# A change to a kernel

A Trainium2 kernel in Tile for eight cores. Each change is traced through the code before it is run; then its result is given, and at the end why.

## The kernel

This version passes the check below.

~~~python
import ml_dtypes
import numpy as np
from concourse import mybir
BF = mybir.dt.bfloat16
F32 = mybir.dt.float32
ALU = mybir.AluOpType
ACT = mybir.ActivationFunctionType
X = mybir.AxisListType.X
E, CAP, D, DFF = 16, 32, 128, 256
NEG = -1e30
SCALE = float(1.0 / np.sqrt(8.0))
def input_shard_spec():
    ax = ("core_a", "core_b", "hbm")
    return {"x": (ax, None, None), "ctx_1024": (ax, None, None)}
def kernel(tc, ins, outs):
    nc = tc.nc
    out = outs[0]
    p = np.arange(128)
    ident = np.eye(128, dtype=np.float32)
    m_self = np.where(p[None, :] <= p[:, None], 0.0, NEG)
    m_cross = np.where(p[None, :] < p[:, None], 0.0, NEG)
    m_cross[0, 0] = 0.0
    iota = np.tile(np.arange(1, CAP + 1), E)[None, :].repeat(128, 0)
    rep = np.zeros((128, 512))
    rep[np.arange(512) // CAP, np.arange(512)] = 1.0
    cbf = np.concatenate([ident, m_self, m_cross, iota, rep], 1).astype(ml_dtypes.bfloat16)
    cf32 = np.concatenate([ident, (p % CAP + 1)[:, None], np.ones((128, 128)), np.full((128, 1), -0.5)], 1).astype(np.float32)
    cbf_d = nc.inline_tensor(cbf, name="cbf_tab")
    cf_d = nc.inline_tensor(cf32, name="cf_tab")
    from contextlib import ExitStack
    with ExitStack() as st:
        cp = st.enter_context(tc.tile_pool(name="consts", bufs=1))
        wk = st.enter_context(tc.tile_pool(name="work", bufs=2))
        psS = st.enter_context(tc.psum_pool(name="psS", bufs=2))
        psM = st.enter_context(tc.psum_pool(name="psM", bufs=4))
        def misc(dt, shape):
            return psM.tile(shape, dt, name="ps_misc", tag="m")
        xt = cp.tile([128, 2, 128], F32, name="xt")
        xb = cp.tile([128, 2, 128], BF, name="xb")
        nc.sync.dma_start(out=xb[:], in_=ins["x"].rearrange("b s d -> s b d"))
        cb = cp.tile([128, 3 * 128 + 1024], BF, name="cb")
        nc.scalar.dma_start(out=cb[:], in_=cbf_d[:, :])
        wn = cp.tile([128, 8, 128], BF, name="wn")
        names = ["L0_attn_Wq", "L0_attn_Wk", "L0_attn_Wv", "L0_attn_Wo",
                 "L0_xattn_Wq", "L0_xattn_Wk", "L0_xattn_Wv", "L0_xattn_Wo"]
        for i, n in enumerate(names):
            eng = nc.sync if i % 2 == 0 else nc.scalar
            eng.dma_start(out=wn[:, i, :], in_=ins[n][:, :])
        ctxb = cp.tile([128, 2, 128], BF, name="ctxb")
        nc.sync.dma_start(out=ctxb[:], in_=ins["ctx_1024"].rearrange("b s d -> s b d"))
        bias = cp.tile([128, 4, 128], BF, name="bias")
        for i, n in enumerate(["L0_attn_bv", "L0_attn_bo", "L0_xattn_bv", "L0_xattn_bo"]):
            nc.gpsimd.dma_start(out=bias[:, i, :], in_=ins[n][:].unsqueeze(0).partition_broadcast(128) if False else ins[n][:].partition_broadcast(128))
        bqn = cp.tile([128, 16], BF, name="bqn")
        bqp = cp.tile([128, 4], F32, name="bqp")
        bqb = cp.tile([128, 4], BF, name="bqb")
        nc.vector.memset(bqb[:], 0.0)
        for g in range(4):
            nc.gpsimd.dma_start(
                out=bqb[32 * g:32 * g + 8, :],
                in_=ins["L0_attn_bq"][:].rearrange("(s g j) -> g j s", s=4, g=4, j=8)[g],
                allow_slow_non_contiguous=True)
        nc.vector.tensor_copy(bqp[:], bqb[:])
        cf = cp.tile([128, 258], F32, name="cf")
        nc.sync.dma_start(out=cf[:], in_=cf_d[:, :])
        rw = cp.tile([128, 144], BF, name="rw")
        nc.scalar.dma_start(out=rw[:, 0:128], in_=ins["L0_ffn_router_w1"][:, :])
        nc.scalar.dma_start(out=rw[:, 128:144], in_=ins["L0_ffn_router_w2"][:, :])
        w1 = cp.tile([128, E, DFF], BF, name="w1")
        w2 = cp.tile([128, E, DFF], BF, name="w2")
        w3 = cp.tile([128, E, 2, D], BF, name="w3")
        for h in range(2):
            es = slice(8 * h, 8 * h + 8)
            nc.sync.dma_start(out=w1[:, es, :], in_=ins["L0_ffn_w1"][es].rearrange("e d f -> d e f"))
            nc.sync.dma_start(out=w2[:, es, :], in_=ins["L0_ffn_w2"][es].rearrange("e d f -> d e f"))
            nc.sync.dma_start(out=w3[:, es, :, :], in_=ins["L0_ffn_w3"][es].rearrange("e (p k) d -> p e k d", k=2))
        ib = cb[:, 0:128]
        maskA = [cb[:, 128:256], cb[:, 256:384]]
        iota_t = cb[:, 384:896].rearrange("p (e c) -> p e c", e=E)
        rep_t = cb[0:16, 896:1408]
        idf = cf[:, 0:128]
        ccol = cf[:, 128:129]
        onesf = cf[0:16, 129:257]
        nc.vector.tensor_copy(xt[:], xb[:])
        rw1f = cp.tile([128, 128], F32, name="rw1f")
        rw2f = cp.tile([128, 16], F32, name="rw2f")
        nc.gpsimd.tensor_copy(rw1f[:], rw[:, 0:128])
        nc.gpsimd.tensor_scalar(rw2f[:], rw[:, 128:144], 0.5, None, ALU.mult)
        wqk = cp.tile([128, 2, 2, 16, 32], BF, name="wqk")
        wvo = cp.tile([128, 2, 2, 128], BF, name="wvo")
        nc.gpsimd.memset(wqk[:], 0.0)
        for a in range(2):
            pw = misc(BF, [128, 4, 128])
            for i in range(4):
                nc.tensor.transpose(pw[:, i, :], wn[:, 4 * a + i, :], ib)
            nc.vector.tensor_copy(wqk[:, a, :, :, 0:8], pw[:, 0:2, :].rearrange("p w (h j) -> p w h j", h=16))
            nc.scalar.copy(wvo[:, a, :, :], pw[:, 2:4, :])
        def lhsT_qk(a, w, s):
            return wqk[:, a, w, 4 * s:4 * s + 4, :].rearrange("p h j -> p (h j)")
        def ident_b4():
            return ib.unsqueeze(1).to_broadcast([128, 4, 128])
        def layernorm(src, dsts, b):
            stt = wk.tile([128, 6], F32, name="bnst")
            mv = wk.tile([128, 2], F32, name="bnmv")
            rs = wk.tile([128, 1], F32, name="bnrs")
            nc.vector.bn_stats(stt[:], src)
            nc.vector.bn_aggr(mv[:], stt[:])
            ve = wk.tile([128, 1], F32, name="bnve")
            nc.vector.tensor_scalar(ve[:], mv[:, 1:2], 1e-5, None, ALU.add)
            nc.gpsimd.tensor_tensor(rs[:], ve[:], cf[:, 257:258], ALU.pow)
            for d in dsts:
                nc.vector.tensor_scalar(d, src, mv[:, 0:1], rs[:], ALU.subtract, ALU.mult)
        def transpose_to(dst, src, idn, dt, eng):
            pt = misc(dt, [128, 128])
            nc.tensor.transpose(pt[:], src, idn)
            if eng == "v":
                nc.vector.tensor_copy(dst, pt[:])
            else:
                nc.scalar.copy(dst, pt[:])
        def project_q(a, b, hT, which):
            pq = misc(F32, [128, 4, 128])
            for s in range(4):
                nc.tensor.matmul(pq[:, s, :], lhsT_qk(a, which, s), hT, start=True, stop=True)
            dst = wk.tile([128, 4, 128], BF, name=f"qk{which}")
            if which == 0 and a == 0:
                nc.vector.tensor_tensor(dst[:], pq[:], bqp[:].unsqueeze(2).to_broadcast([128, 4, 128]), ALU.add)
            else:
                nc.scalar.copy(dst[:], pq[:])
            return dst
        def project_v(a, b, srcT):
            pv = misc(F32, [128, 128])
            nc.tensor.matmul(pv[:], ib, bias[:, 2 * a, :], start=True, stop=False)
            nc.tensor.matmul(pv[:], srcT, wvo[:, a, 0, :], start=False, stop=True)
            va = wk.tile([128, 16, 9], BF, name="vaug")
            nc.gpsimd.memset(va[:, :, 8:9], 1.0)
            nc.scalar.copy(va[:, :, 0:8], pv[:].rearrange("p (h j) -> p h j", h=16))
            return va
        def attention(a, b, qT, kT, va, resid, dst):
            mk = maskA[a]
            po = misc(F32, [128, 16, 9])
            for hf in range(2):
                sq = psS.tile([128, 2, 4, 128], F32, name="sq", tag="S")
                st_ = psS.tile([128, 2, 4, 128], F32, name="st", tag="S")
                nm = wk.tile([128, 2, 4], BF, name="negm")
                for g2 in range(2):
                    nc.tensor.matmul(sq[:, g2], ib, mk.unsqueeze(1).to_broadcast([128, 4, 128]), start=True, stop=False)
                for s in range(4):
                    for g2 in range(2):
                        r = slice(32 * (2 * hf + g2), 32 * (2 * hf + g2) + 8)
                        nc.tensor.matmul(sq[:, g2, s], qT[r, s, :], kT[r, s, :], start=False, stop=(s == 3))
                nc.vector.tensor_reduce(nm[:], sq[:], X, ALU.max, negate=True)
                for g2 in range(2):
                    nc.tensor.matmul(st_[:, g2], mk, ident_b4(), start=True, stop=False)
                for s in range(4):
                    for g2 in range(2):
                        r = slice(32 * (2 * hf + g2), 32 * (2 * hf + g2) + 8)
                        nc.tensor.matmul(st_[:, g2, s], kT[r, s, :], qT[r, s, :], start=False, stop=False)
                for g2 in range(2):
                    for s in range(4):
                        nc.tensor.matmul(st_[:, g2, s], nm[:, g2, s:s + 1].to_broadcast([128, 128]), ib, start=False, stop=(s == 3))
                pe = wk.tile([128, 2, 4, 128], BF, name="pexp")
                nc.scalar.activation(pe[:], st_[:], ACT.Exp, scale=SCALE)
                for g2 in range(2):
                    for s in range(4):
                        h = 4 * s + 2 * hf + g2
                        nc.tensor.matmul(po[:, h, :], pe[:, g2, s, :], va[:, h, :], start=True, stop=True)
            rz = wk.tile([128, 16], F32, name="rz")
            ob = wk.tile([128, 16, 8], BF, name="ob")
            nc.vector.reciprocal(rz[:], po[:, :, 8:9].rearrange("p h o -> p (h o)"))
            nc.vector.tensor_tensor(ob[:], po[:, :, 0:8], rz[:].unsqueeze(2).to_broadcast([128, 16, 8]), ALU.mult)
            oT = wk.tile([128, 128], BF, name="oT")
            transpose_to(oT[:], ob[:].rearrange("p h j -> p (h j)"), ib, BF, "s")
            pr = misc(F32, [128, 128])
            nc.tensor.matmul(pr[:], ib, bias[:, 2 * a + 1, :], start=True, stop=False)
            nc.tensor.matmul(pr[:], oT[:], wvo[:, a, 1, :], start=False, stop=True)
            nc.vector.tensor_tensor(dst, pr[:], resid, ALU.add)
        def self_attn(b):
            h = wk.tile([128, 128], BF, name="h1")
            layernorm(xt[:, b, :], [h[:]], b)
            hT = wk.tile([128, 128], BF, name="h1T")
            transpose_to(hT[:], h[:], ib, BF, "s")
            q = project_q(0, b, hT[:], 0)
            k = project_q(0, b, hT[:], 1)
            v = project_v(0, b, hT[:])
            x1 = wk.tile([128, 128], F32, name="x1")
            attention(0, b, q, k, v, xt[:, b, :], x1[:])
            return x1
        def ctx_kv(b):
            cT = wk.tile([128, 128], BF, name="cT")
            transpose_to(cT[:], ctxb[:, b, :], ib, BF, "s")
            return project_q(1, b, cT[:], 1), project_v(1, b, cT[:])
        def cross_attn(b, x1, k, v):
            h = wk.tile([128, 128], BF, name="h2")
            layernorm(x1[:], [h[:]], b)
            hT = wk.tile([128, 128], BF, name="h2T")
            transpose_to(hT[:], h[:], ib, BF, "s")
            q = project_q(1, b, hT[:], 0)
            x2 = wk.tile([128, 128], F32, name="x2")
            attention(1, b, q, k, v, x1[:], x2[:])
            return x2
        def moe(b, x2):
            hf = wk.tile([128, 128], F32, name="h3f")
            hb = wk.tile([128, 128], BF, name="h3b")
            layernorm(x2[:], [hf[:], hb[:]], b)
            hT = wk.tile([128, 128], F32, name="h3T")
            transpose_to(hT[:], hf[:], idf, F32, "s")
            pr = misc(F32, [128, 128])
            nc.tensor.matmul(pr[:], rw1f[:], hT[:], start=True, stop=True)
            th = wk.tile([128, 128], F32, name="rth")
            nc.scalar.activation(th[:], pr[:], ACT.Tanh, scale=0.5)
            sT = wk.tile([128, 128], F32, name="rsT")
            nc.vector.scalar_tensor_tensor(sT[:], th[:], 1.0, pr[:], ALU.add, ALU.mult)
            pl = misc(F32, [16, 128])
            nc.tensor.matmul(pl[:], rw2f[:], sT[:], start=True, stop=True)
            l0 = wk.tile([16, 128], F32, name="l0")
            nc.scalar.copy(l0[:], pl[:])
            mx = wk.tile([16, 32], F32, name="mx")
            cur = pl
            for r in range(4):
                nc.vector.max(mx[:, 8 * r:8 * r + 8], cur[:])
                if r < 3:
                    nxt = wk.tile([16, 128], F32, name=f"mr{r}")
                    nc.vector.match_replace(nxt[:], mx[:, 8 * r:8 * r + 8], cur[:], -3.0e38)
                    cur = nxt
            nmax = wk.tile([16, 1], F32, name="nmax")
            nc.vector.tensor_scalar(nmax[:], mx[:, 0:1], -1.0, None, ALU.mult)
            ex = wk.tile([16, 128], F32, name="ex")
            zs = wk.tile([16, 2], F32, name="zs")
            nc.scalar.activation(ex[:], l0[:], ACT.Exp, bias=nmax[:], accum_out=zs[:, 0:1])
            mkT = wk.tile([16, 128], F32, name="mkT")
            nc.vector.tensor_scalar(mkT[:], l0[:], mx[:, 31:32], None, ALU.is_ge)
            ps_ = wk.tile([16, 128], F32, name="posS")
            nc.vector.tensor_tensor_scan(ps_[:], onesf, mkT[:], 0.0, ALU.mult, ALU.add)
            pm = wk.tile([16, 128], BF, name="posM")
            nc.vector.tensor_tensor(pm[:], ps_[:], mkT[:], ALU.mult)
            pp = misc(BF, [128, 16])
            nc.tensor.transpose(pp[:], pm[:], ib[0:16, 0:16])
            pos = wk.tile([128, 16], F32, name="pos")
            nc.vector.tensor_copy(pos[:], pp[:])
            sel = wk.tile([128, E, CAP], BF, name="sel")
            nc.vector.tensor_tensor(sel[:], iota_t, pos[:].unsqueeze(2).to_broadcast([128, E, CAP]), ALU.is_equal)
            pg = misc(F32, [128, 512])
            nc.tensor.matmul(pg[:], hb[:], sel[:].rearrange("p e c -> p (e c)"), start=True, stop=True)
            hg = wk.tile([128, 512], BF, name="hg")
            nc.scalar.copy(hg[:], pg[:])
            em = wk.tile([16, 128], F32, name="em")
            nc.vector.scalar_tensor_tensor(em[:], l0[:], mx[:, 31:32], ex[:], ALU.is_ge, ALU.mult, accum_out=zs[:, 1:2])
            dn = wk.tile([16, 1], F32, name="dn")
            nc.vector.scalar_tensor_tensor(dn[:], zs[:, 0:1], 1e-9, zs[:, 1:2], ALU.mult, ALU.add)
            nc.vector.reciprocal(dn[:], dn[:])
            wt = wk.tile([16, 128], BF, name="wt")
            nc.vector.tensor_scalar(wt[:], em[:], dn[:], 0.5, ALU.mult, ALU.mult)
            prr = misc(F32, [128, 4, 128])
            prw = misc(F32, [128, 4, 128])
            for g in range(4):
                nc.tensor.matmul(prr[:, g], rep_t[:, 128 * g:128 * g + 128], pm[:], start=True, stop=True)
                nc.tensor.matmul(prw[:, g], rep_t[:, 128 * g:128 * g + 128], wt[:], start=True, stop=True)
            wrs = wk.tile([128, 4, 128], BF, name="wrs")
            nc.scalar.copy(wrs[:], prw[:])
            selw = wk.tile([128, 4, 128], BF, name="selw")
            nc.vector.scalar_tensor_tensor(selw[:], prr[:], ccol, wrs[:], ALU.is_equal, ALU.mult)
            gp = psS.tile([128, E, 2, CAP], F32, name="gp", tag="S")
            vp = psS.tile([128, E, 2, CAP], F32, name="vp", tag="S")
            gv = wk.tile([128, E, 2, CAP], BF, name="gv")
            gth = wk.tile([128, 2, 512], F32, name="gth")
            gt1 = wk.tile([128, 2, 512], F32, name="gt1")
            eo = misc(F32, [128, 4, 128])
            for hh in range(2):
                for e in range(8 * hh, 8 * hh + 8):
                    for w, dstp in ((w1, gp), (w2, vp)):
                        for k in range(2):
                            nc.tensor.matmul(dstp[:, e, k, :], w[:, e, k::2], hg[:, 32 * e:32 * e + 32], start=True, stop=True)
                es = slice(8 * hh, 8 * hh + 8)
                gsl = gp[:, es].rearrange("p e k c -> p (e k c)")
                vsl = vp[:, es].rearrange("p e k c -> p (e k c)")
                nc.scalar.activation(gth[:, hh], gsl, ACT.Tanh, scale=0.5)
                nc.vector.scalar_tensor_tensor(gt1[:, hh], gth[:, hh], 1.0, gsl, ALU.add, ALU.mult)
                nc.vector.tensor_tensor(gv[:, es].rearrange("p e k c -> p (e k c)"), gt1[:, hh], vsl, ALU.mult)
                for e in range(8 * hh, 8 * hh + 8):
                    r = slice(32 * (e % 4), 32 * (e % 4) + 32)
                    for k in range(2):
                        nc.tensor.matmul(eo[r, e // 4, :], gv[:, e, k, :], w3[:, e, k, :], start=(k == 0), stop=(k == 1))
            eos = wk.tile([128, 4, 128], BF, name="eos")
            nc.scalar.copy(eos[:], eo[:])
            pc = misc(F32, [128, 128])
            for g in range(4):
                nc.tensor.matmul(pc[:], selw[:, g, :], eos[:, g, :], start=(g == 0), stop=(g == 3))
            return pc
        every = [cp.tile([128, 8, 128], BF, name=f"every{b}") for b in range(2)]
        x1s, x2s = {}, {}
        for b in range(2):
            x1s[b] = self_attn(b)
        kv = [ctx_kv(b) for b in range(2)]
        for b in range(2):
            x2s[b] = cross_attn(b, x1s[b], *kv[b])
        for b in range(2):
            pc = moe(b, x2s[b])
            y = wk.tile([128, 128], BF, name="y")
            nc.vector.tensor_tensor(y[:], pc[:], x2s[b][:], ALU.add)
            with tc.collective(replica_groups=[list(range(8))], shared_outs=[every[b][:]], sems=1) as cc:
                (recv,) = cc.sems
                cc.remote_dma_broadcast_einops(every[b][:], y[:], remote_sem=recv, repeat="R p f -> S p R f")
                cc.wait_inc(recv, 16, acquire=[every[b][:]])
            nc.sync.dma_start(out=out.rearrange("(r b) s d -> b s r d", b=2)[b], in_=every[b][:])
~~~

## The check

Each version is built for the chip and then run in the instruction-level simulator with its race detector on. The run must end, and the outputs must be finite and agree with the reference within bounds. A version can fail by a data race, a semaphore race, a deadlock, NaN or inf, wrong values, a read of memory that it has not written, or a refusal by the build. The simulator fills memory that was never written with NaN and refuses most reads of bytes that still belong to an earlier tile. Tile gives a tile its slot at its first write; tiles of one tag take their slots in the order in which the code first writes them, while other ready work may be reordered; a deadlock over slots is found when the kernel is built.

## Change 1, to the kernel above

~~~diff
--- before.py
+++ after.py
@@ -20,13 +20,14 @@
     m_self = np.where(p[None, :] <= p[:, None], 0.0, NEG)
     m_cross = np.where(p[None, :] < p[:, None], 0.0, NEG)
     m_cross[0, 0] = 0.0
+    mrow = (p % 32 == 8).astype(np.float32)
     iota = np.tile(np.arange(1, CAP + 1), E)[None, :].repeat(128, 0)
     rep = np.zeros((128, 512))
     rep[np.arange(512) // CAP, np.arange(512)] = 1.0
-    cbf = np.concatenate([ident, m_self, m_cross, iota, rep], 1).astype(ml_dtypes.bfloat16)
-    cf32 = np.concatenate([ident, (p % CAP + 1)[:, None], np.ones((128, 128)), np.full((128, 1), -0.5)], 1).astype(np.float32)
-    cbf_d = nc.inline_tensor(cbf, name="cbf_tab")
-    cf_d = nc.inline_tensor(cf32, name="cf_tab")
+    bft = lambda *t: np.concatenate(t, 1).astype(ml_dtypes.bfloat16)
+    id_d = nc.inline_tensor(bft(ident), name="ident_tab")
+    mk_d = nc.inline_tensor(bft(m_self, m_cross, mrow[:, None], np.zeros((128, 1))), name="mask_tab")
+    cb_d = nc.inline_tensor(bft(iota, rep, (p % CAP + 1)[:, None], np.zeros((128, 1))), name="route_tab")
     from contextlib import ExitStack
     with ExitStack() as st:
         cp = st.enter_context(tc.tile_pool(name="consts", bufs=1))
@@ -35,70 +36,101 @@
         psM = st.enter_context(tc.psum_pool(name="psM", bufs=4))
         def misc(dt, shape):
             return psM.tile(shape, dt, name="ps_misc", tag="m")
-        xt = cp.tile([128, 2, 128], F32, name="xt")
         xb = cp.tile([128, 2, 128], BF, name="xb")
-        nc.sync.dma_start(out=xb[:], in_=ins["x"].rearrange("b s d -> s b d"))
-        cb = cp.tile([128, 3 * 128 + 1024], BF, name="cb")
-        nc.scalar.dma_start(out=cb[:], in_=cbf_d[:, :])
+        idt = cp.tile([128, 128], BF, name="idt")
+        mkt = cp.tile([128, 258], BF, name="mkt")
         wn = cp.tile([128, 8, 128], BF, name="wn")
-        names = ["L0_attn_Wq", "L0_attn_Wk", "L0_attn_Wv", "L0_attn_Wo",
-                 "L0_xattn_Wq", "L0_xattn_Wk", "L0_xattn_Wv", "L0_xattn_Wo"]
-        for i, n in enumerate(names):
-            eng = nc.sync if i % 2 == 0 else nc.scalar
-            eng.dma_start(out=wn[:, i, :], in_=ins[n][:, :])
         ctxb = cp.tile([128, 2, 128], BF, name="ctxb")
-        nc.sync.dma_start(out=ctxb[:], in_=ins["ctx_1024"].rearrange("b s d -> s b d"))
-        bias = cp.tile([128, 4, 128], BF, name="bias")
-        for i, n in enumerate(["L0_attn_bv", "L0_attn_bo", "L0_xattn_bv", "L0_xattn_bo"]):
-            nc.gpsimd.dma_start(out=bias[:, i, :], in_=ins[n][:].unsqueeze(0).partition_broadcast(128) if False else ins[n][:].partition_broadcast(128))
-        bqn = cp.tile([128, 16], BF, name="bqn")
-        bqp = cp.tile([128, 4], F32, name="bqp")
-        bqb = cp.tile([128, 4], BF, name="bqb")
-        nc.vector.memset(bqb[:], 0.0)
-        for g in range(4):
-            nc.gpsimd.dma_start(
-                out=bqb[32 * g:32 * g + 8, :],
-                in_=ins["L0_attn_bq"][:].rearrange("(s g j) -> g j s", s=4, g=4, j=8)[g],
-                allow_slow_non_contiguous=True)
-        nc.vector.tensor_copy(bqp[:], bqb[:])
-        cf = cp.tile([128, 258], F32, name="cf")
-        nc.sync.dma_start(out=cf[:], in_=cf_d[:, :])
+        brow = cp.tile([1, 4, 128], BF, name="brow")
+        bvc = cp.tile([128, 2], BF, name="bvc")
         rw = cp.tile([128, 144], BF, name="rw")
-        nc.scalar.dma_start(out=rw[:, 0:128], in_=ins["L0_ffn_router_w1"][:, :])
-        nc.scalar.dma_start(out=rw[:, 128:144], in_=ins["L0_ffn_router_w2"][:, :])
+        cb = cp.tile([128, 1026], BF, name="cb")
         w1 = cp.tile([128, E, DFF], BF, name="w1")
         w2 = cp.tile([128, E, DFF], BF, name="w2")
         w3 = cp.tile([128, E, 2, D], BF, name="w3")
+        wqk = cp.tile([128, 2, 2, 16, 32], BF, name="wqk")
+        wvo = cp.tile([128, 2, 2, 128], BF, name="wvo")
+        brp = cp.tile([1, 2, 16, 32], BF, name="brp")
+        mhalf = cp.tile([128, 1], F32, name="mhalf")
+        one1 = cp.tile([1, 128], BF, name="one1")
+        onesf = cp.tile([16, 128], F32, name="onesf")
+        wnames = ["L0_attn_Wq", "L0_attn_Wk", "L0_attn_Wv", "L0_attn_Wo",
+                  "L0_xattn_Wq", "L0_xattn_Wk", "L0_xattn_Wv", "L0_xattn_Wo"]
+        def ldw(eng, i):
+            eng.dma_start(out=wn[:, i, :], in_=ins[wnames[i]][:, :])
+        addk = cp.tile([128, 4], F32, name="addk")
+        mrow_t = cp.tile([128, 1], F32, name="mrow")
+        negm = [cp.tile([128, 4, 4, 32], BF, name=f"negm{b}") for b in range(2)]
+        nc.sync.dma_start(out=xb[:], in_=ins["x"].rearrange("b s d -> s b d"))
+        nc.scalar.dma_start(out=idt[:], in_=id_d[:, :])
+        ldw(nc.gpsimd, 0)
+        ldw(nc.sync, 1)
+        ldw(nc.scalar, 2)
+        nc.gpsimd.dma_start(out=mkt[:], in_=mk_d[:, :])
+        nc.gpsimd.dma_start(out=brow[:, 0, :], in_=ins["L0_attn_bq"][:].unsqueeze(0))
+        nc.sync.dma_start(out=brow[:, 1, :], in_=ins["L0_attn_bk"][:].unsqueeze(0))
+        ldw(nc.sync, 3)
+        ldw(nc.sync, 5)
+        nc.sync.dma_start(out=ctxb[:], in_=ins["ctx_1024"].rearrange("b s d -> s b d"))
+        ldw(nc.sync, 6)
+        ldw(nc.sync, 4)
+        ldw(nc.sync, 7)
+        nc.gpsimd.dma_start(out=bvc[:, 0:1], in_=ins["L0_attn_bv"][:].unsqueeze(1), allow_slow_non_contiguous=True)
+        nc.gpsimd.dma_start(out=brow[:, 2, :], in_=ins["L0_attn_bo"][:].unsqueeze(0))
+        nc.sync.dma_start(out=bvc[:, 1:2], in_=ins["L0_xattn_bv"][:].unsqueeze(1), allow_slow_non_contiguous=True)
+        nc.sync.dma_start(out=brow[:, 3, :], in_=ins["L0_xattn_bo"][:].unsqueeze(0))
+        nc.sync.dma_start(out=rw[:, 0:128], in_=ins["L0_ffn_router_w1"][:, :])
+        nc.sync.dma_start(out=rw[:, 128:144], in_=ins["L0_ffn_router_w2"][:, :])
+        nc.sync.dma_start(out=cb[:], in_=cb_d[:, :])
         for h in range(2):
             es = slice(8 * h, 8 * h + 8)
             nc.sync.dma_start(out=w1[:, es, :], in_=ins["L0_ffn_w1"][es].rearrange("e d f -> d e f"))
             nc.sync.dma_start(out=w2[:, es, :], in_=ins["L0_ffn_w2"][es].rearrange("e d f -> d e f"))
             nc.sync.dma_start(out=w3[:, es, :, :], in_=ins["L0_ffn_w3"][es].rearrange("e (p k) d -> p e k d", k=2))
-        ib = cb[:, 0:128]
-        maskA = [cb[:, 128:256], cb[:, 256:384]]
-        iota_t = cb[:, 384:896].rearrange("p (e c) -> p e c", e=E)
-        rep_t = cb[0:16, 896:1408]
-        idf = cf[:, 0:128]
-        ccol = cf[:, 128:129]
-        onesf = cf[0:16, 129:257]
-        nc.vector.tensor_copy(xt[:], xb[:])
+        nc.vector.memset(mhalf[:], -0.5)
+        nc.vector.memset(wqk[:, 0], 0.0)
+        nc.vector.memset(brp[:], 0.0)
+        nc.vector.memset(one1[:], 1.0)
+        nc.gpsimd.memset(negm[0][:], 0.0)
+        nc.gpsimd.memset(negm[1][:], 0.0)
+        ib = idt[:]
+        iota_t = cb[:, 0:512].rearrange("p (e c) -> p e c", e=E)
+        rep_t = cb[0:16, 512:1024]
+        idf_t = cp.tile([128, 128], F32, name="idf")
+        ccol_t = cp.tile([128, 1], F32, name="ccol")
+        idf, ccol = idf_t[:], ccol_t[:]
+        onesf = onesf[:]
         rw1f = cp.tile([128, 128], F32, name="rw1f")
         rw2f = cp.tile([128, 16], F32, name="rw2f")
-        nc.gpsimd.tensor_copy(rw1f[:], rw[:, 0:128])
-        nc.gpsimd.tensor_scalar(rw2f[:], rw[:, 128:144], 0.5, None, ALU.mult)
-        wqk = cp.tile([128, 2, 2, 16, 32], BF, name="wqk")
-        wvo = cp.tile([128, 2, 2, 128], BF, name="wvo")
-        nc.gpsimd.memset(wqk[:], 0.0)
-        for a in range(2):
+        def prep_weights(a):
             pw = misc(BF, [128, 4, 128])
             for i in range(4):
                 nc.tensor.transpose(pw[:, i, :], wn[:, 4 * a + i, :], ib)
             nc.vector.tensor_copy(wqk[:, a, :, :, 0:8], pw[:, 0:2, :].rearrange("p w (h j) -> p w h j", h=16))
             nc.scalar.copy(wvo[:, a, :, :], pw[:, 2:4, :])
+        bo_t = [cp.tile([128, 128], F32, name=f"bo{a}") for a in range(2)]
+        def prep_qk_bias():
+            nc.vector.tensor_copy(brp[:, :, :, 0:8], brow[:, 0:2, :].rearrange("p w (h j) -> p w h j", h=16))
+            nc.vector.tensor_copy(mrow_t[:], mkt[:, 256:257])
+            pb = misc(F32, [128, 4])
+            for s in range(4):
+                nc.tensor.matmul(pb[:, s:s + 1], brp_s(1, s), one1[:, 0:1], start=True, stop=True)
+            nc.vector.tensor_scalar(addk[:], pb[:], mrow_t[:], None, ALU.add)
+        def brp_s(w, s):
+            return brp[:, w, 4 * s:4 * s + 4, :].rearrange("p h j -> p (h j)")
+        def prep_out_bias(a):
+            pb = misc(F32, [128, 128])
+            nc.tensor.matmul(pb[:], bvc[:, a:a + 1].to_broadcast([128, 128]), wvo[:, a, 1, :], start=True, stop=False)
+            nc.tensor.matmul(pb[:], one1[:], brow[:, 2 + a, :], start=False, stop=True)
+            nc.scalar.copy(bo_t[a][:], pb[:])
+        def prep_router():
+            nc.gpsimd.memset(onesf, 1.0)
+            nc.gpsimd.tensor_copy(idf, ib)
+            nc.gpsimd.tensor_copy(ccol, cb[:, 1024:1025])
+            nc.gpsimd.tensor_copy(rw1f[:], rw[:, 0:128])
+            nc.gpsimd.tensor_scalar(rw2f[:], rw[:, 128:144], 0.5, None, ALU.mult)
         def lhsT_qk(a, w, s):
             return wqk[:, a, w, 4 * s:4 * s + 4, :].rearrange("p h j -> p (h j)")
-        def ident_b4():
-            return ib.unsqueeze(1).to_broadcast([128, 4, 128])
         def layernorm(src, dsts, b):
             stt = wk.tile([128, 6], F32, name="bnst")
             mv = wk.tile([128, 2], F32, name="bnmv")
@@ -107,7 +139,7 @@
             nc.vector.bn_aggr(mv[:], stt[:])
             ve = wk.tile([128, 1], F32, name="bnve")
             nc.vector.tensor_scalar(ve[:], mv[:, 1:2], 1e-5, None, ALU.add)
-            nc.gpsimd.tensor_tensor(rs[:], ve[:], cf[:, 257:258], ALU.pow)
+            nc.gpsimd.tensor_tensor(rs[:], ve[:], mhalf[:], ALU.pow)
             for d in dsts:
                 nc.vector.tensor_scalar(d, src, mv[:, 0:1], rs[:], ALU.subtract, ALU.mult)
         def transpose_to(dst, src, idn, dt, eng):
@@ -117,49 +149,66 @@
                 nc.vector.tensor_copy(dst, pt[:])
             else:
                 nc.scalar.copy(dst, pt[:])
-        def project_q(a, b, hT, which):
+        def project_q(a, hT):
             pq = misc(F32, [128, 4, 128])
             for s in range(4):
-                nc.tensor.matmul(pq[:, s, :], lhsT_qk(a, which, s), hT, start=True, stop=True)
-            dst = wk.tile([128, 4, 128], BF, name=f"qk{which}")
-            if which == 0 and a == 0:
-                nc.vector.tensor_tensor(dst[:], pq[:], bqp[:].unsqueeze(2).to_broadcast([128, 4, 128]), ALU.add)
+                nc.tensor.matmul(pq[:, s, :], lhsT_qk(a, 0, s), hT, start=(s == 0), stop=(s == 3 and a == 1))
+                if a == 0:
+                    nc.tensor.matmul(pq[:, s, :], brp_s(0, s), one1[:], start=False, stop=(s == 3))
+            qT = wk.tile([128, 4, 128], BF, name="qT")
+            nc.scalar.copy(qT[:], pq[:])
+            return pq, qT
+        def project_k(a, hT):
+            pk = misc(F32, [128, 4, 128])
+            for s in range(4):
+                nc.tensor.matmul(pk[:, s, :], lhsT_qk(a, 1, s), hT, start=True, stop=True)
+            kT = wk.tile([128, 4, 128], BF, name="kT")
+            if a == 0:
+                nc.vector.tensor_tensor(kT[:], pk[:], addk[:].unsqueeze(2).to_broadcast([128, 4, 128]), ALU.add)
             else:
-                nc.scalar.copy(dst[:], pq[:])
-            return dst
+                nc.scalar.activation(kT[:], pk[:], ACT.Identity, bias=mrow_t[:])
+            return kT
         def project_v(a, b, srcT):
             pv = misc(F32, [128, 128])
-            nc.tensor.matmul(pv[:], ib, bias[:, 2 * a, :], start=True, stop=False)
-            nc.tensor.matmul(pv[:], srcT, wvo[:, a, 0, :], start=False, stop=True)
+            nc.tensor.matmul(pv[:], srcT, wvo[:, a, 0, :], start=True, stop=True)
             va = wk.tile([128, 16, 9], BF, name="vaug")
             nc.gpsimd.memset(va[:, :, 8:9], 1.0)
             nc.scalar.copy(va[:, :, 0:8], pv[:].rearrange("p (h j) -> p h j", h=16))
             return va
-        def attention(a, b, qT, kT, va, resid, dst):
-            mk = maskA[a]
+        def attention(a, b, q, kT, va, resid, dst):
+            pq, qT = q
+            mk = mkt[:, 128 * a:128 * a + 128].unsqueeze(1).to_broadcast([128, 4, 128])
+            nm = negm[b]
+            def rows(hf, g2):
+                return slice(32 * (2 * hf + g2), 32 * (2 * hf + g2) + 9)
+            for hf in range(2):
+                sq = psS.tile([128, 2, 4, 128], F32, name="sq", tag="S")
+                for g2 in range(2):
+                    nc.tensor.matmul(sq[:, g2], ib, mk, start=True, stop=False)
+                for s in range(4):
+                    for g2 in range(2):
+                        r = rows(hf, g2)
+                        nc.tensor.matmul(sq[:, g2, s], qT[r, s, :], kT[r, s, :], start=False, stop=(s == 3))
+                nc.vector.tensor_reduce(nm[:, :, 2 * hf:2 * hf + 2, 8].rearrange("p s g -> p g s"), sq[:], X, ALU.max, negate=True)
+            for s in range(4):
+                nc.tensor.matmul(pq[:, s, :], nm[:, s].rearrange("p g j -> p (g j)"), ib, start=False, stop=(s == 3), skip_group_check=True)
+            qm = wk.tile([128, 4, 128], BF, name="qm")
+            nc.scalar.copy(qm[:], pq[:])
             po = misc(F32, [128, 16, 9])
             for hf in range(2):
-                sq = psS.tile([128, 2, 4, 128], F32, name="sq", tag="S")
                 st_ = psS.tile([128, 2, 4, 128], F32, name="st", tag="S")
-                nm = wk.tile([128, 2, 4], BF, name="negm")
-                for g2 in range(2):
-                    nc.tensor.matmul(sq[:, g2], ib, mk.unsqueeze(1).to_broadcast([128, 4, 128]), start=True, stop=False)
                 for s in range(4):
                     for g2 in range(2):
-                        r = slice(32 * (2 * hf + g2), 32 * (2 * hf + g2) + 8)
-                        nc.tensor.matmul(sq[:, g2, s], qT[r, s, :], kT[r, s, :], start=False, stop=(s == 3))
-                nc.vector.tensor_reduce(nm[:], sq[:], X, ALU.max, negate=True)
-                for g2 in range(2):
-                    nc.tensor.matmul(st_[:, g2], mk, ident_b4(), start=True, stop=False)
-                for s in range(4):
-                    for g2 in range(2):
-                        r = slice(32 * (2 * hf + g2), 32 * (2 * hf + g2) + 8)
-                        nc.tensor.matmul(st_[:, g2, s], kT[r, s, :], qT[r, s, :], start=False, stop=False)
-                for g2 in range(2):
-                    for s in range(4):
-                        nc.tensor.matmul(st_[:, g2, s], nm[:, g2, s:s + 1].to_broadcast([128, 128]), ib, start=False, stop=(s == 3))
+                        r = rows(hf, g2)
+                        nc.tensor.matmul(st_[:, g2, s], kT[r, s, :], qm[r, s, :], start=True, stop=True)
                 pe = wk.tile([128, 2, 4, 128], BF, name="pexp")
                 nc.scalar.activation(pe[:], st_[:], ACT.Exp, scale=SCALE)
+                pf = pe[:].rearrange("p g s q -> p (g s) q")
+                if a == 0:
+                    nc.gpsimd.affine_select(pf, pf, [[0, 8], [1, 128]], ALU.is_ge, 0.0, base=0, channel_multiplier=-1)
+                else:
+                    nc.gpsimd.affine_select(pf[:, :, 1:128], pf[:, :, 1:128], [[0, 8], [1, 127]], ALU.is_ge, 0.0, base=0, channel_multiplier=-1)
+                    nc.gpsimd.affine_select(pf[:, :, 0:1], pf[:, :, 0:1], [[0, 8], [1, 1]], ALU.is_ge, 0.0, base=0, channel_multiplier=-1)
                 for g2 in range(2):
                     for s in range(4):
                         h = 4 * s + 2 * hf + g2
@@ -171,32 +220,35 @@
             oT = wk.tile([128, 128], BF, name="oT")
             transpose_to(oT[:], ob[:].rearrange("p h j -> p (h j)"), ib, BF, "s")
             pr = misc(F32, [128, 128])
-            nc.tensor.matmul(pr[:], ib, bias[:, 2 * a + 1, :], start=True, stop=False)
-            nc.tensor.matmul(pr[:], oT[:], wvo[:, a, 1, :], start=False, stop=True)
+            nc.tensor.matmul(pr[:], oT[:], wvo[:, a, 1, :], start=True, stop=True)
             nc.vector.tensor_tensor(dst, pr[:], resid, ALU.add)
         def self_attn(b):
             h = wk.tile([128, 128], BF, name="h1")
-            layernorm(xt[:, b, :], [h[:]], b)
+            layernorm(xb[:, b, :], [h[:]], b)
             hT = wk.tile([128, 128], BF, name="h1T")
             transpose_to(hT[:], h[:], ib, BF, "s")
-            q = project_q(0, b, hT[:], 0)
-            k = project_q(0, b, hT[:], 1)
+            q = project_q(0, hT[:])
+            k = project_k(0, hT[:])
             v = project_v(0, b, hT[:])
             x1 = wk.tile([128, 128], F32, name="x1")
-            attention(0, b, q, k, v, xt[:, b, :], x1[:])
+            xr = wk.tile([128, 128], F32, name="xr")
+            nc.gpsimd.tensor_tensor(xr[:], xb[:, b, :], bo_t[0][:], ALU.add)
+            attention(0, b, q, k, v, xr[:], x1[:])
             return x1
         def ctx_kv(b):
             cT = wk.tile([128, 128], BF, name="cT")
             transpose_to(cT[:], ctxb[:, b, :], ib, BF, "s")
-            return project_q(1, b, cT[:], 1), project_v(1, b, cT[:])
+            return project_k(1, cT[:]), project_v(1, b, cT[:])
         def cross_attn(b, x1, k, v):
             h = wk.tile([128, 128], BF, name="h2")
             layernorm(x1[:], [h[:]], b)
             hT = wk.tile([128, 128], BF, name="h2T")
             transpose_to(hT[:], h[:], ib, BF, "s")
-            q = project_q(1, b, hT[:], 0)
+            q = project_q(1, hT[:])
             x2 = wk.tile([128, 128], F32, name="x2")
-            attention(1, b, q, k, v, x1[:], x2[:])
+            xr = wk.tile([128, 128], F32, name="x1r")
+            nc.gpsimd.tensor_tensor(xr[:], x1[:], bo_t[1][:], ALU.add)
+            attention(1, b, q, k, v, xr[:], x2[:])
             return x2
         def moe(b, x2):
             hf = wk.tile([128, 128], F32, name="h3f")
@@ -288,8 +340,15 @@
             return pc
         every = [cp.tile([128, 8, 128], BF, name=f"every{b}") for b in range(2)]
         x1s, x2s = {}, {}
-        for b in range(2):
-            x1s[b] = self_attn(b)
+        prep_weights(0)
+        prep_qk_bias()
+        prep_out_bias(0)
+        x1s[0] = self_attn(0)
+        x1s[1] = self_attn(1)
+        nc.gpsimd.memset(wqk[:, 1], 0.0)
+        prep_weights(1)
+        prep_out_bias(1)
+        prep_router()
         kv = [ctx_kv(b) for b in range(2)]
         for b in range(2):
             x2s[b] = cross_attn(b, x1s[b], *kv[b])
~~~

### Trace

1. The hunks in order.
 - Tables: one bf16 and one fp32 table become `id_d` (128 columns), `mk_d` (128+128+1+1=258) and `cb_d` (512+512+1+1=1026). `mrow` is new.
 - Consts: `xt`, `cf`, `bias`, `bqn`, `bqb`, `bqp` go. `idt`, `mkt`, `brow`, `bvc`, `brp`, `mhalf`, `one1`, `onesf`, `addk`, `mrow_t`, `negm[0..1]`, `idf_t`, `ccol_t`, `bo_t` come. DMA queues are reassigned.
 - Prep functions: weights, q/k bias, output bias, router constants.
 - `layernorm`: `mhalf` replaces a `cf` column.
 - `project_q`/`project_k`: `pq` (tag `m`) stays live into `attention`.
 - `attention`: the maximum enters as a ninth contraction row, and masking follows exp through `affine_select`.
 - Residuals: `xr` adds the output bias.
 - Tail: call order.

2. Tables. `mkt[:, 256:257]` is column 128+128, which is `mrow`. `cb[:, 1024:1025]` is 512+512, the `p % CAP + 1` column, at most 32 and exact in bf16. `rep_t = cb[0:16, 512:1024]` matches. Index and shape agree for each.

3. Does every new buffer have a writer before its first read? `wn` gets indices 0 (gpsimd), 2 (scalar) and 1,3,5,6,4,7 (sync): all eight. `brow` rows 0 to 3 each get a DMA, and so does each `bvc` column. `brp` is memset whole, then columns 0:8 are copied. `wqk[:, 0]` is zeroed on vector at the start, and `nc.gpsimd.memset(wqk[:, 1], 0.0)` stands before `prep_weights(1)`. `onesf`, `idf`, `ccol`, `rw1f`, `rw2f` are written by `prep_router()`, called before `moe`. `bo_t[0]` precedes `self_attn(0)`, and `bo_t[1]` precedes `cross_attn`. No name of the removed tiles is left in `moe`, which uses `idf`, `ccol`, `onesf`, `iota_t`, `rep_t`, all rebound.

4. DMA legality. Could a bias on sync need a cast, which the Trainium skill restricts to GpSimd-issued DMA? The old code loaded biases only on gpsimd; x and the weights went on sync or scalar into BF tiles, so those inputs are bf16. The bias dtypes are not printed; uniform bf16 is likely, and a small risk remains. `bvc` as [128,1] moves 128 two-byte runs, far below any descriptor limit.

5. Written bits in `pq`, a=0. s=0: `start=(s == 0)` clears the 2 KiB bank's bits and overwrites columns 0..127; the `brp` matmul with start=False adds. s=1: start=False finds columns 128..255 clear, overwrites, then the bias adds. s=3 ends likewise, with stop on the bias matmul. For a=1 the first matmul of s=1..3 also overwrites clear columns, and stop falls at s=3. This is the one-first-clear idiom the Trainium skill gives for a bank, with disjoint columns. Every group thus starts on fresh data.

6. The later accumulation: `nc.tensor.matmul(pq[:, s, :], nm[:, s]..., ib, start=False, ..., skip_group_check=True)`. No start=True hits this bank in between, since `pk`, `pv`, `sq` are other tiles. The bits are set, so it adds. The scalar copy to `qT` reads `pq` first; Tile orders that read before the new write. Values: out[32g+j, q] = nm[q, s, g, j], nonzero only at j=8. Before this, row 32g+8 is 0, because `wqk` and `brp` are zero at j=8.

7. Does row 8 do the right thing? `kT` row 32g+8 is 0+1: a=0 through `addk = pb + mrow_t`, a=1 through `bias=mrow_t[:]`. In `sq`, row 8 gives 0·1=0. In `st_`, `qm` row 8 gives -max for query q, the same for every key. Rounding of the maximum is therefore common to a query and cancels in the normalisation. Adding bk, formerly absent, shifts each query's scores uniformly, which also cancels.

8. `nm[:, :, 2 * hf:2 * hf + 2, 8]` is [128,4,2], rearranged to [128,2,4], equal to the reduction of `sq` [128,2,4,128]. Partition g=2hf+g2 matches `rows(hf, g2)`: 0..8, 32..40, 64..72, 96..104. Starts are multiples of 32 and head 4s+g agrees with `po`. The rest of `negm` is zeroed, and batches use separate tiles.

9. Masking. `pe` is [key, g, s, q]. a=0: q - key >= 0 keeps key <= q, as `m_self`. a=1: over slice 1:128, index i=q-1 keeps key <= q-1, as `m_cross`; for q=0, -key >= 0 keeps key 0 only. At q=1, i=0 keeps key 0; at q=127, i=126 keeps keys 0..126. Operands are SBUF, so GpSimd may touch them.

10. Can exp overflow, now that future keys are unmasked while the maximum is over allowed keys? Overflow needs a raw score excess of about 250 (88/0.354). Inputs after layernorm with ordinarily scaled weights and 8-wide heads stay far lower. The weight scale is not printed, so this closes only on likelihood.

11. Folded bias. Probabilities sum to 1, so bv passes through: `prep_out_bias` computes bv·Wo^T (lhsT a broadcast column, rhs `wvo[:, a, 1, :]`) plus `one1 × brow[2+a]`, which is bo. `xr` carries it into the residual. Values equal the old ones.

12. PSUM slots. `psS` takes 2 × 4 KiB = 4 banks, `psM` takes 4: eight. Tag `m` in self attention: pt, pq, pk, pv, po, pt, pr. When `po` is first written, pt, pk and pv have readers that do not depend on it, and `pq` is last read by the `qm` copy, earlier. Tag `S`: sq, sq, st, st; the first st needs sq of hf=0 reduced, which needs only the matmuls before it. `kv` holds two `kT` and two `vaug` on bufs=2, after both self attentions have consumed theirs. No cycle appears.

13. PSUM collisions. `sq[:, g2]` and `st_[:, g2]` are 2 KiB each, so each row tile of a pair has its own bank. The K=1 bias matmuls follow K=128 ones on TensorE in one bank; that is full-array then row tile 0, not two row tiles of one tiling mode, which is the hazard the Trainium skill names. Cross-engine accesses are ordered by Tile.

14. Operands: `kT` add has one PSUM input; the `addk` scalar pointer is fp32 [128,1]; the GpSimd adds read SBUF only. All are legal by the printed engine rules.

15. Weighing. No certain fault was found. The riskiest new access is the reopened accumulation into `pq`; it closes on `start=False` with the bits set by the earlier matmuls. Residual risks are the check's view of that group, the bias dtype and exp overflow. The forecast is a pass.

Verdict before the run: it passes the check (chance of passing: 82 in 100).

### Result

The version passed the check.

## Why change 1 passed

A near version produced NaN or inf:

~~~text
concourse.bass_interp.WorkerFailure: Worker process crashed during simulation: 1 (exit code 1), 2 (exit code 1), 3 (exit code 1), 4 (exit code 1), 5 (exit code 1), 6 (exit code 1), 7 (exit code 1), 8 (exit code 1)
Worker 1 raised bass_rust.NonfiniteError: sq_224 has 31752 nonfinite elements, 24.224853515625%
(The other workers' errors are in this exception's `raised`, and on stderr.)
~~~

From that version to this one (the hunks that bear on the fault; 8 others are left out):

~~~diff
--- before.py
+++ after.py
@@ -8,5 +8,5 @@
 X = mybir.AxisListType.X
 E, CAP, D, DFF = 16, 32, 128, 256
-BLK, NBLK = 6, 22
+NEG = -1e30
 SCALE = float(1.0 / np.sqrt(8.0))
 def input_shard_spec():
@@ -18,12 +18,8 @@
     p = np.arange(128)
     ident = np.eye(128, dtype=np.float32)
-    mk_k = np.zeros((128, 128))
-    mk_q = [np.zeros((128, 128)), np.zeros((128, 128))]
-    for g in range(4):
-        for j in range(NBLK):
-            r, lo = 32 * g + 8 + j, BLK * j
-            mk_k[r] = np.where(p >= lo, -np.exp2(40.0 * (np.minimum(p, lo + BLK) - lo) - 120.0), 0.0)
-            for i, qe in enumerate((p, np.maximum(p - 1, 0))):
-                mk_q[i][r] = np.where(qe // BLK == j, np.exp2(100.0 - 40.0 * (qe - lo)), 0.0)
+    m_self = np.where(p[None, :] <= p[:, None], 0.0, NEG)
+    m_cross = np.where(p[None, :] < p[:, None], 0.0, NEG)
+    m_cross[0, 0] = 0.0
+    mrow = (p % 32 == 8).astype(np.float32)
     iota = np.tile(np.arange(1, CAP + 1), E)[None, :].repeat(128, 0)
     rep = np.zeros((128, 512))
@@ -108,16 +109,14 @@
             nc.vector.tensor_copy(wqk[:, a, :, :, 0:8], pw[:, 0:2, :].rearrange("p w (h j) -> p w h j", h=16))
             nc.scalar.copy(wvo[:, a, :, :], pw[:, 2:4, :])
-        addc = cp.tile([128, 2, 4, 128], BF, name="addc")
         bo_t = [cp.tile([128, 128], F32, name=f"bo{a}") for a in range(2)]
         def prep_qk_bias():
             nc.vector.tensor_copy(brp[:, :, :, 0:8], brow[:, 0:2, :].rearrange("p w (h j) -> p w h j", h=16))
-            pb = misc(F32, [128, 2, 4])
-            for w in range(2):
-                for s in range(4):
-                    nc.tensor.matmul(pb[:, w, s:s + 1], brp[:, w, 4 * s:4 * s + 4, :].rearrange("p h j -> p (h j)"),
-                                     one1[:, 0:1], start=True, stop=True)
-            for w in range(2):
-                nc.vector.tensor_tensor(addc[:, w], mkt[:, w, :].unsqueeze(1).to_broadcast([128, 4, 128]),
-                                        pb[:, w, :].unsqueeze(2).to_broadcast([128, 4, 128]), ALU.add)
+            nc.vector.tensor_copy(mrow_t[:], mkt[:, 256:257])
+            pb = misc(F32, [128, 4])
+            for s in range(4):
+                nc.tensor.matmul(pb[:, s:s + 1], brp_s(1, s), one1[:, 0:1], start=True, stop=True)
+            nc.vector.tensor_scalar(addk[:], pb[:], mrow_t[:], None, ALU.add)
+        def brp_s(w, s):
+            return brp[:, w, 4 * s:4 * s + 4, :].rearrange("p h j -> p (h j)")
         def prep_out_bias(a):
             pb = misc(F32, [128, 128])
@@ -151,12 +150,23 @@
             else:
                 nc.scalar.copy(dst, pt[:])
-        def project_q(a, b, hT, which):
+        def project_q(a, hT):
             pq = misc(F32, [128, 4, 128])
             for s in range(4):
-                nc.tensor.matmul(pq[:, s, :], lhsT_qk(a, which, s), hT, start=True, stop=True)
-            dst = wk.tile([128, 4, 128], BF, name=f"qk{which}")
-            add = addc[:, which] if a == 0 else mkt[:, 2 - which, :].unsqueeze(1).to_broadcast([128, 4, 128])
-            nc.vector.tensor_tensor(dst[:], pq[:], add, ALU.add)
-            return dst
+                nc.tensor.matmul(pq[:, s, :], lhsT_qk(a, 0, s), hT, start=(s == 0), stop=(s == 3 and a == 1))
+                if a == 0:
+                    nc.tensor.matmul(pq[:, s, :], brp_s(0, s), one1[:], start=False, stop=(s == 3))
+            qT = wk.tile([128, 4, 128], BF, name="qT")
+            nc.scalar.copy(qT[:], pq[:])
+            return pq, qT
+        def project_k(a, hT):
+            pk = misc(F32, [128, 4, 128])
+            for s in range(4):
+                nc.tensor.matmul(pk[:, s, :], lhsT_qk(a, 1, s), hT, start=True, stop=True)
+            kT = wk.tile([128, 4, 128], BF, name="kT")
+            if a == 0:
+                nc.vector.tensor_tensor(kT[:], pk[:], addk[:].unsqueeze(2).to_broadcast([128, 4, 128]), ALU.add)
+            else:
+                nc.scalar.activation(kT[:], pk[:], ACT.Identity, bias=mrow_t[:])
+            return kT
         def project_v(a, b, srcT):
             pv = misc(F32, [128, 128])
@@ -166,24 +176,38 @@
             nc.scalar.copy(va[:, :, 0:8], pv[:].rearrange("p (h j) -> p h j", h=16))
             return va
-        def attention(a, b, qT, kT, va, resid, dst):
+        def attention(a, b, q, kT, va, resid, dst):
+            pq, qT = q
+            mk = mkt[:, 128 * a:128 * a + 128].unsqueeze(1).to_broadcast([128, 4, 128])
+            nm = negm[b]
+            def rows(hf, g2):
+                return slice(32 * (2 * hf + g2), 32 * (2 * hf + g2) + 9)
+            for hf in range(2):
+                sq = psS.tile([128, 2, 4, 128], F32, name="sq", tag="S")
+                for g2 in range(2):
+                    nc.tensor.matmul(sq[:, g2], ib, mk, start=True, stop=False)
+                for s in range(4):
+                    for g2 in range(2):
+                        r = rows(hf, g2)
+                        nc.tensor.matmul(sq[:, g2, s], qT[r, s, :], kT[r, s, :], start=False, stop=(s == 3))
+                nc.vector.tensor_reduce(nm[:, :, 2 * hf:2 * hf + 2, 8].rearrange("p s g -> p g s"), sq[:], X, ALU.max, negate=True)
+            for s in range(4):
+                nc.tensor.matmul(pq[:, s, :], nm[:, s].rearrange("p g j -> p (g j)"), ib, start=False, stop=(s == 3), skip_group_check=True)
+            qm = wk.tile([128, 4, 128], BF, name="qm")
+            nc.scalar.copy(qm[:], pq[:])
             po = misc(F32, [128, 16, 9])
             for hf in range(2):
-                sq = psS.tile([128, 2, 4, 128], F32, name="sq", tag="S")
                 st_ = psS.tile([128, 2, 4, 128], F32, name="st", tag="S")
-                nm = wk.tile([128, 2, 4], BF, name="negm")
                 for s in range(4):
                     for g2 in range(2):
-                        r = slice(32 * (2 * hf + g2), 32 * (2 * hf + g2) + 30)
-                        nc.tensor.matmul(sq[:, g2, s], qT[r, s, :], kT[r, s, :], start=True, stop=True)
-                nc.vector.tensor_reduce(nm[:], sq[:], X, ALU.max, negate=True)
-                for s in range(4):
-                    for g2 in range(2):
-                        r = slice(32 * (2 * hf + g2), 32 * (2 * hf + g2) + 30)
-                        nc.tensor.matmul(st_[:, g2, s], kT[r, s, :], qT[r, s, :], start=(s == 0), stop=False)
-                for g2 in range(2):
-                    for s in range(4):
-                        nc.tensor.matmul(st_[:, g2, s], nm[:, g2, s:s + 1].to_broadcast([128, 128]), ib, start=False, stop=(s == 3))
+                        r = rows(hf, g2)
+                        nc.tensor.matmul(st_[:, g2, s], kT[r, s, :], qm[r, s, :], start=True, stop=True)
                 pe = wk.tile([128, 2, 4, 128], BF, name="pexp")
                 nc.scalar.activation(pe[:], st_[:], ACT.Exp, scale=SCALE)
+                pf = pe[:].rearrange("p g s q -> p (g s) q")
+                if a == 0:
+                    nc.gpsimd.affine_select(pf, pf, [[0, 8], [1, 128]], ALU.is_ge, 0.0, base=0, channel_multiplier=-1)
+                else:
+                    nc.gpsimd.affine_select(pf[:, :, 1:128], pf[:, :, 1:128], [[0, 8], [1, 127]], ALU.is_ge, 0.0, base=0, channel_multiplier=-1)
+                    nc.gpsimd.affine_select(pf[:, :, 0:1], pf[:, :, 0:1], [[0, 8], [1, 1]], ALU.is_ge, 0.0, base=0, channel_multiplier=-1)
                 for g2 in range(2):
                     for s in range(4):
~~~

The place most easily broken is the mask inside the score product. In the near version the causal mask rode as contraction rows beside the 8 head rows: `mk_k` holds up to 2^120 in magnitude and `mk_q` up to 2^100, so each table is finite. Their product at key p and query lo+t is -2^(40·(min(p-lo,6)-t)-20). A difference of 4 gives 2^140, past fp32's range below 2^128; a difference of 3 gives 2^100.

The count pins it. With a=0, offsets t=0, 1, 2 overflow from p=lo+4, lo+5, lo+6. Over 21 blocks that is 1344+1323+1302=3969 per head, and over 8 heads of `sq` 31752, the message's number (24.22% of 131072).

In this version `nc.tensor.matmul(sq[:, g2], ib, mk, start=True, stop=False)` adds the mask through the identity: each masked term is 1 × `NEG`, -1e30, and the others are 0. `st_` carries no mask; `affine_select` zeroes the future keys after exp. Row 8 contributes 0 in `sq` and minus the query's maximum in `st_`. The deciding rule is fp32 range applied to the code's constants, with non-finite values refused per the message.

On a chip. No chip run of this version is shown, and a pass in the simulator leaves that open.

The trace in hindsight. The forecast was right. Steps 7 to 9 carried it: the ninth row's values, the `negm` layout and the three `affine_select` ranges. Steps 5 and 6 closed the reopened `pq` bank correctly. The trace never asked whether the mask sum in `sq` stays finite, which is what broke the near version; step 10 looked only at exp. The result settles, for the checker's inputs, the doubts of step 4 (bias dtype, build) and step 10 (exp overflow), and step 15's about the check's view of the accumulation group. Larger scores are not run.

To carry over. When a mask is moved into or out of a matmul's contraction, compute the largest product over all masked pairs against fp32's range, not the size of each table. When it moves past the exp, bound the unmasked scores too.
